# A change to a kernel

A Trainium2 kernel in raw Bass. Each change is traced through the code before it is run; then its result is given, and at the end why.

## The inputs

From the reference program:

~~~python
kernel_name = 'mk_recurrent_d2_jaxref_r8_72f45d'
~~~

The reference program's inputs, by name, type and shape:

~~~text
L0_attn_hidden_states: float32 [2, 1024, 256]
L0_attn_W_in: float32 [10304, 256]
L0_attn_conv_w: float32 [6144, 4]
L0_attn_conv_b: float32 [6144]
L0_attn_dt_bias: float32 [64]
L0_attn_A_log: float32 [64]
L0_attn_D: float32 [64]
L0_attn_norm_weight: float32 [4096]
L0_attn_W_out: float32 [256, 4096]
L0_ffn_SU_ug: float32 [256]
L0_ffn_SU_dp: float32 [1024]
L0_ffn_Wscale_ug: float32 [2048]
L0_ffn_Wscale_dp: float32 [256]
L0_ffn_W_up: float32 [1024, 256]
L0_ffn_W_gate: float32 [1024, 256]
L0_ffn_W_down: float32 [256, 1024]
L1_attn_Wq: float32 [256, 256]
L1_attn_bq: float32 [256]
L1_attn_Wk: float32 [256, 256]
L1_attn_bk: float32 [256]
L1_attn_Wv: float32 [256, 256]
L1_attn_bv: float32 [256]
L1_attn_Wo: float32 [256, 256]
L1_attn_bo: float32 [256]
L1_ffn_gate_w: float32 [16, 256]
L1_ffn_expert_gate_up: float32 [16, 352, 256]
L1_ffn_expert_down: float32 [16, 256, 176]
L1_ffn_shared_gate_up: float32 [1408, 256]
L1_ffn_shared_down: float32 [256, 704]
L1_ffn_shared_gate_vec: float32 [1, 256]
~~~

## The kernel

This version passes the check below. Parts that the changes do not touch are left out, as marked.

~~~python
import numpy as np
from contextlib import ExitStack
import concourse.bass as bass
from concourse import mybir
ACT = mybir.ActivationFunctionType
ALU = mybir.AluOpType
AX = mybir.AxisListType
F32 = mybir.dt.float32
F32R = mybir.dt.float32r
BF16 = mybir.dt.bfloat16
U32 = mybir.dt.uint32
P = 128
T = 2048
D = 256
# ... lines 15 to 19 left out
GX = GH * HP
INTER = H0 * HP
Q = 128
CPS = 1024 // Q
# ... lines 24 to 36 left out
    def bank(self, name, n=512, dt=F32):
# ... lines 38 to 47 left out
def from_one(eng, *sems, by=1):
    for sem in sems:
        eng.sem_inc(sem, by)
# ... lines 51 to 54 left out
def layernorm(nc, tag, X, x_dram, XH, XL, ident):
    with ExitStack() as ctx:
# ... lines 57 to 64 left out
        with nc.Block() as block:
# ... lines 66 to 76 left out
            def _(dve):
# ... lines 78 to 80 left out
                with dve.Fori(0, NT) as t:
# ... lines 82 to 94 left out
                with dve.Fori(0, NT // 2) as i:
# ... lines 96 to 104 left out
            def _(pe):
                from_one(pe, transposed)
                with pe.Fori(0, NT // 2) as i:
# ... lines 108 to 115 left out
            def _(act):
                with act.Fori(0, NT // 2) as i:
# ... lines 118 to 120 left out
def decay_tables(nc, w_dt, dt_bias, a_log, XH, XL, ident, TE1, TDT, TDTD, DCH, cs3):
    with ExitStack() as ctx:
# ... lines 123 to 135 left out
        with nc.Block() as block:
# ... lines 137 to 157 left out
            def _(pe):
# ... lines 159 to 165 left out
                with pe.Fori(0, NCH) as c:
# ... lines 167 to 172 left out
                for i in range(2):
                    pe.matmul(pd[i][:, :], last127[:, :],
                              TE1[:, :, :, :].rearrange("p g c h -> p (g c h)")[:, i * 512:(i + 1) * 512],
# ... lines 176 to 191 left out
            def _(dve):
# ... lines 193 to 200 left out
                then(dve.tensor_copy(wh[:, :, :], w[:, :, :]))
                then(dve.tensor_tensor(wl[:, :, :], w[:, :, :], wh[:, :, :].bitcast(F32), ALU.subtract))
                dve.wait_ge(a, 5)
                then(dve.tensor_scalar(aneg[:, :], aneg[:, :], -1.0, None, ALU.mult))
                then(dve.tensor_scalar(r[:, :], z[:, :], 0.0, None, ALU.max))
                then(dve.scalar_tensor_tensor(u[:, :], r[:, :], -2.0, z[:, :], ALU.mult, ALU.add))
                dve.wait_ge(a, 6)
                then(dve.tensor_scalar(u[:, :], e[:, :], 1.0, None, ALU.add))
                dve.wait_ge(a, 7)
                then(dve.tensor_scalar(z[:, :], u[:, :], 1.0, None, ALU.is_equal))
                then(dve.tensor_tensor(ln[:, :], ln[:, :], z[:, :], ALU.add))
                then(dve.scalar_tensor_tensor(u[:, :], u[:, :], -1.0, z[:, :], ALU.add, ALU.add))
                then(dve.reciprocal(u[:, :], u[:, :]))
                then(dve.tensor_tensor(e[:, :], e[:, :], ln[:, :], ALU.mult))
                then(dve.tensor_tensor(e[:, :], e[:, :], u[:, :], ALU.mult))
                then(dve.tensor_tensor(z[:, :], e[:, :], r[:, :], ALU.add))
                then(dve.memset(u[:, :], 1.0))
                then(dve.memset(u[:, :].rearrange("p (c q) -> p c q", q=Q)[:, :, 0:1], 0.0))
                then(dve.tensor_scalar(r[:, :], z[:, :], aneg[:, 0:1], None, ALU.mult))
                then(dve.tensor_tensor_scan(ln[:, :], u[:, :], r[:, :], 0.0, ALU.mult, ALU.add))
                cs_c = ln[:, :].rearrange("p (c q) -> p c q", q=Q)
                then(dve.tensor_tensor(r[:, :].rearrange("p (c q) -> p c q", q=Q),
                                       cs_c[:, :, Q - 1:Q].to_broadcast([P, NCH, Q]), cs_c, ALU.subtract))
                dve.wait_ge(a, 9)
                then(dve.tensor_copy(e[H0:P, :], z[H0:P, :]))
                then(dve.tensor_tensor(z[:, :], z[:, :], r[:, :], ALU.mult))
                then(dve.tensor_scalar(r[:, :].bitcast(U32), ln[:, :].bitcast(U32), 0xFFFF0000, None, ALU.bitwise_and))
                then(dve.tensor_tensor(ln[:, :], ln[:, :], r[:, :], ALU.subtract))
                then(dve.tensor_scalar(u[:, :].bitcast(U32), ln[:, :].bitcast(U32), 0xFFFF0000, None, ALU.bitwise_and))
                then(dve.tensor_tensor(ln[:, :], ln[:, :], u[:, :], ALU.subtract))
                with dve.Fori(0, NCH) as c:
                    dve.wait_ge(turned, c + 1)
                    dve.tensor_copy(st1[:, :], e[:, bass.ds(c * Q, Q)])
                    dve.tensor_copy(st2[:, :], z[:, bass.ds(c * Q, Q)]).then_inc(staged, 1)
                    dve.wait_ge(turned, c + 2)
                    for tab, at in ((TE1, 0), (TDT, 1), (TDTD, 2)):
                        last = dve.tensor_copy(tab[:, :, c, :],
                                               pt[:, at * H0:(at + 1) * H0].rearrange("p (g h) -> p g h", g=G0))
                    last.then_inc(kept, 1)
# ... lines 240 to 246 stand in the diff
          mask4, ident, TE1, TDT, TDTD, DCH, ACC):
    NIT = G0 * 2
    with ExitStack() as ctx:
        s = Scope(nc, ctx, "mix")
        w_raw = s.sb("w_raw", [P, KD, GX + 2 * N0 + GX])
        NXBC = GX + 2 * N0
        wx_hi, wx_lo = (s.sb(n, [P, KD, NXBC], F32R) for n in ("wx_hi", "wx_lo"))
        wg_hi, wg_lo = (s.sb(n, [P, 2, KD, GX], F32R) for n in ("wg_hi", "wg_lo"))
        wo_raw, wo = s.sb("wo_raw", [P, GX // P, D]), s.sb("wo", [P, 2, GX // P, D])
        xs = [[s.sb(f"xs{b}{part}", [P, KD, TB], F32R) for part in range(2)] for b in range(2)]
        cw, cb = s.sb("cw", [P, G0, NCT, 4]), s.sb("cb", [P, G0, NCT])
        nw, dsk = s.sb("nw", [P, INTER // P]), s.sb("dsk", [P, H0])
        xp = [s.sb(f"xp{j}", [P, TB + 3]) for j in range(2)]
        halo = s.sb("halo", [P, NCT, 3])
        cv = [s.sb(f"cv{j}", [P, NCT, TB]) for j in range(2)]
        cth = [s.sb(f"cth{j}", [P, TB]) for j in range(2)]
        xtok, xdt, xdtd, xd, sg, t1, y, gt = (
            [s.sb(f"{n}{j}", [P, GX]) for j in range(2)] for n in ("xtok", "xdt", "xdtd", "xd", "sg", "t1", "y", "gt"))
        btok = [s.sb(f"btok{j}", [P, N0]) for j in range(2)]
        lm = [s.sb(f"lm{j}", [P, GH, Q]) for j in range(2)]
        tg, junk, carry, decayed = (s.sb(n, [P, GX]) for n in ("tg", "junk", "carry", "decayed"))
        ss, rs = ([s.sb(f"{n}{j}", [P, 1]) for j in range(2)] for n in ("ss", "rs"))
        half, eps_sum, zero = s.sb("half", [P, 1]), s.sb("eps_sum", [P, 1]), s.sb("zero", [P, 1])
        rl = [s.sb(f"rl{j}", [27, GH, Q], BF16) for j in range(2)]
        ll = [s.sb(f"ll{j}", [27, Q], BF16) for j in range(2)]
        maskb, identb = s.sb("maskb", [P, 4 * Q], BF16), s.sb("identb", [P, P], BF16)
        pp, pxt, pmisc, pyos, pyd, pgt = (s.bank(n) for n in ("pp", "pxt", "pmisc", "pyos", "pyd", "pgt"))
        pd = s.bank("pd", 1024)
        tabs_in, const, made, self_v, made_v, halo_v = (
            s.sem(n) for n in ("tabs_in", "const", "made", "self_v", "made_v", "halo_v"))
        w_in_s, wx_split, wg_split, wo_split, pool_v = (
            s.sem(n) for n in ("w_in", "wx_split", "wg_split", "wo_split", "pool_v"))
        xs_in, cs_in = ([s.sem(f"{n}{j}") for j in range(2)] for n in ("xs_in", "cs_in"))
        (proj_done, xp_filled, pp_free, taps_done, cth_done, conv_done, xt_done, misc_done, d_done, gate_done,
         gt_done, op_done, yo_done, yd_done, s_done, xtok_ready, btok_ready, l_done, tg_done, sq_done, gts_done,
         m_done, sg_done, t1_done, t1x_done, y_done, z_done, carry_done, acc_done, xops_done, cd_done, rs_done) = (
            s.sem(n) for n in (
                "proj_done", "xp_filled", "pp_free", "taps_done", "cth_done", "conv_done", "xt_done", "misc_done",
                "d_done", "gate_done", "gt_done", "op_done", "yo_done", "yd_done", "s_done", "xtok_ready",
                "btok_ready", "l_done", "tg_done", "sq_done", "gts_done", "m_done", "sg_done", "t1_done", "t1x_done",
                "y_done", "z_done", "carry_done", "acc_done", "xops_done", "cd_done", "rs_done"))
        masks_f, rows_f, ones_f = junk, y[0], xp[0]
        hi_v, lo_v = (a.rearrange("(k p) t -> p k t", p=P) for a in (xs_hi, xs_lo))
        def heads(ap, it, j):
            flat = ap[:, :, :, :].rearrange("p g (b s) h -> p (g b) (s h)", b=2)
            return flat[:, it, j * GH:(j + 1) * GH].unsqueeze(2).to_broadcast([P, GH, HP])
        def by_head(ap):
            return ap[:, :].rearrange("p (h c) -> p h c", h=GH)
# ... lines 295 to 305 stand in the diff
                sp.dma_start(cw[:, :, :, :], conv_w).then_inc(tabs_in, 16)
                sp.dma_start(cb[:, :, :], conv_b).then_inc(tabs_in, 16)
                sp.dma_start(nw[:, :], norm_w).then_inc(tabs_in, 16)
                sp.dma_start(dsk[:, :], d_skip.partition_broadcast(P)).then_inc(tabs_in, 16)
                sp.dma_start(masks_f[:, :], mask4).then_inc(const, 16)
                sp.dma_start(rows_f[0:27, :], sel_rows[:, 0:512]).then_inc(const, 16)
                sp.dma_start(y[1][0:27, :], sel_rows[:, 512:1024]).then_inc(const, 16)
                sp.dma_start(ones_f[0:27, 0:Q], one_rows).then_inc(const, 16)
                def load_weights(it):
                    sp.dma_start(w_raw[:, :, :], w_in[it // 2]).then_inc(w_in_s, 16)
                    sp.dma_start(wo_raw[:, :, :], w_out[it // 2]).then_inc(w_in_s, 16)
                def load_xs(it, blk):
                    at = bass.ds((it % 2) * (T // 2) + blk * TB, TB)
                    sp.dma_start(xs[blk][0][:, :, :].bitcast(F32), hi_v[:, :, at]).then_inc(xs_in[blk], 16)
                    sp.dma_start(xs[blk][1][:, :, :].bitcast(F32), lo_v[:, :, at]).then_inc(xs_in[blk], 16)
                def load_cs(it, j):
                    g, at = it // 2, bass.ds((it % 2) * (T // 2) + j * Q, Q)
                    sp.dma_start(rl[j % 2][0:3, :, :], cs3[:, bass.ds(g * GH, GH), at]).then_inc(cs_in[j % 2], 16)
                    for i in range(3):
                        sp.dma_start(ll[j % 2][3 + i * GH:3 + (i + 1) * GH, :],
                                     cs3[i, bass.ds(g * GH, GH), at]).then_inc(cs_in[j % 2], 16)
                load_weights(0)
                load_xs(0, 0)
                load_xs(0, 1)
# ... lines 330 to 336 stand in the diff
                        if j == 1:
                            sp.wait_ge(wo_split, it + 1)
                            sp.wait_ge(wg_split, it + 1)
                            sp.wait_ge(wx_split, it + 1)
                            load_weights(it + 1)
                        if j == 5:
                            sp.wait_ge(gate_done, it * CPS + 5)
                            load_xs(it + 1, 0)
                    if not last:
                        sp.wait_ge(gate_done, it * CPS + 9)
                        load_xs(it + 1, 1)
                iterations(sp, body)
            @block.gpsimd
            def _(pool):
                from_one(pool, xops_done, t1x_done)
                from_one(pool, rs_done, by=2)
                def split_x(it):
                    pool.wait_ge(w_in_s, 32 * (it + 1))
                    pool.tensor_tensor(wx_hi[:, :, :], w_raw[:, :, 0:NXBC], zero[:, :].unsqueeze(2).to_broadcast([P, KD, NXBC]), ALU.add).then_inc(pool_v, 1)
                    pool.wait_ge(pool_v, 2 * it + 1)
                    pool.tensor_tensor(wx_lo[:, :, :], w_raw[:, :, 0:NXBC], wx_hi[:, :, :].bitcast(F32),
                                       ALU.subtract).then_inc(wx_split, 1)
                def split_g(it):
                    pool.wait_ge(w_in_s, 32 * (it + 1))
                    pool.tensor_tensor(wg_hi[:, it % 2, :, :], w_raw[:, :, NXBC:], zero[:, :].unsqueeze(2).to_broadcast([P, KD, GX]), ALU.add).then_inc(pool_v, 1)
                    pool.wait_ge(pool_v, 2 * it + 2)
                    pool.tensor_tensor(wg_lo[:, it % 2, :, :], w_raw[:, :, NXBC:], wg_hi[:, it % 2, :, :].bitcast(F32),
                                       ALU.subtract).then_inc(wg_split, 1)
                    pool.tensor_tensor(wo[:, it % 2, :, :], wo_raw[:, :, :],
                                       nw[:, bass.ds((it // 2) * (GX // P), GX // P)].unsqueeze(2).to_broadcast([P, GX // P, D]),
                                       ALU.mult).then_inc(wo_split, 1)
                pool.memset(half[:, :], -0.5).then_inc(self_v, 1)
                pool.memset(eps_sum[:, :], 4 * EPS * GX).then_inc(self_v, 1)
                pool.wait_ge(tabs_in, 64)
                pool.tensor_scalar(nw[:, :], nw[:, :], float(GX) ** 0.5, None, ALU.mult).then_inc(self_v, 1)
                pool.memset(zero[:, :], 0.0).then_inc(self_v, 1)
                pool.wait_ge(self_v, 4)
# ... lines 374 to 402 stand in the diff
                            pool.tensor_tensor(by_head(xd[o]), by_head(xtok[o]),
                                               dsk[:, bass.ds((it // 2) * GH, GH)].unsqueeze(2).to_broadcast([P, GH, HP]),
                                               ALU.mult).then_inc(xops_done, 1)
                            pool.wait_ge(xops_done, c8 + sl + 1)
                        if not last and sl == 3:
                            pool.wait_ge(proj_done, it * 12 + 12)
                            split_x(it + 1)
                        if not last and sl == 5:
                            pool.wait_ge(gate_done, c8)
                            pool.wait_ge(acc_done, c8)
                            split_g(it + 1)
                iterations(pool, body)
            @block.tensor
            def _(pe):
                from_one(pe, d_done, gate_done, gt_done, op_done, yd_done, xt_done, misc_done, yo_done, s_done)
                def project(m, wait_m, ct, blk):
                    pe.wait_ge(pp_free, wait_m)
                    for k in range(KD):
                        cols = slice(ct * P, (ct + 1) * P)
                        last_mm = matmul3(pe, pp[:, :], wx_hi[:, k, cols], wx_lo[:, k, cols], xs[blk][0][:, k, :],
                                          xs[blk][1][:, k, :], k == 0, k == KD - 1)
                    last_mm.then_inc(proj_done, 1)
                pe.wait_ge(wx_split, 1)
                pe.wait_ge(xs_in[0], 32)
                for ct in range(NCT):
# ... lines 428 to 440 stand in the diff
                        if sl < CPS:
# ... lines 442 to 457 stand in the diff
                            for h in range(GH):
                                last_mm = pe.matmul(pyd[:, h * HP:(h + 1) * HP], lm[j % 2][:, h, :],
                                                    xdt[j % 2][:, h * HP:(h + 1) * HP], start=True, stop=True)
                            last_mm.then_inc(yd_done, 1)
# ... lines 462 to 468 stand in the diff
                                last_mm = pe.matmul(bank, identb[:, :], maskb[:, :], start=False, stop=True)
                            last_mm.then_inc(d_done, 1)
                        if 0 <= j < CPS - 1:
                            pe.wait_ge(btok_ready, c8 + j + 1)
                            if j:
                                pe.wait_ge(t1_done, c7 + j)
                            else:
                                pe.wait_ge(t1_done, c7)
                            pe.matmul(pyos[:, :], btok[j % 2][:, :], xdtd[j % 2][:, :], start=True, stop=True).then_inc(s_done, 1)
                        if sl < CPS:
                            if sl == 0:
# ... lines 480 to 497 stand in the diff
                            last_mm.then_inc(gt_done, 1)
                        def tile(m, ct, blk):
                            if m == 0:
                                pe.wait_ge(xs_in[1], 32 * (it + 1))
                            if m == NCT:
                                pe.wait_ge(wx_split, it + 2)
                                pe.wait_ge(xs_in[0], 32 * (it + 2))
# ... lines 505 to 518 stand in the diff
                            tile(*t)
                iterations(pe, body)
            @block.scalar
            def _(act):
                from_one(act, xtok_ready, btok_ready, l_done, tg_done, sq_done, gts_done)
                def fill(it, done, m, ct, blk, g):
                    act.wait_ge(proj_done, done + 1)
                    if it is not None or ct >= 2:
                        act.wait_ge(taps_done, done - 1)
                    act.activation(xp[m % 2][:, 3:], pp[:, :], ACT.Copy).then_inc(xp_filled, 1)
                    if m < NCT and it is not None:
                        act.wait_ge(yd_done, it * CPS + 1)
                    elif it is not None:
                        act.wait_ge(s_done, it * (CPS - 1) + 5)
                    act.activation(cv[blk][:, ct, :], pp[:, :], ACT.Identity, bias=cb[:, g, ct:ct + 1],
                                   scale=cw[:, g, ct, 3:4]).then_inc(pp_free, 1)
                def squash(it, done, m, ct, blk):
                    act.wait_ge(taps_done, done + 1)
                    if it is not None or ct >= 2:
                        act.wait_ge(conv_done, done - 1)
                    act.activation(cth[m % 2][:, :], cv[blk][:, ct, :], ACT.Tanh).then_inc(cth_done, 1)
                act.wait_ge(made, 1)
                for ct in range(NCT):
# ... lines 542 to 573 stand in the diff
                        for m, ct, blk in tiles:
                            squash(it, it * 12 + 6 + m, m, ct, blk)
                iterations(act, body)
            @block.vector
            def _(dve):
                from_one(dve, m_done, sg_done, y_done, z_done, acc_done, t1_done, carry_done)
                dve.wait_ge(tabs_in, 64)
                dve.tensor_scalar(cw[:, :, :, :], cw[:, :, :, :], 0.5, None, ALU.mult).then_inc(made_v, 1)
                dve.tensor_scalar(cb[:, :, :], cb[:, :, :], 0.5, None, ALU.mult).then_inc(made_v, 1)
                dve.memset(ACC[:, :, :], 0.0).then_inc(made_v, 1)
                dve.wait_ge(const, 64)
                dve.tensor_copy(maskb[:, :], masks_f[:, :]).then_inc(made_v, 1)
                dve.tensor_copy(identb[:, :], ident[:, :]).then_inc(made_v, 1)
                for o in range(2):
                    dve.tensor_copy(ll[o][:, :], ones_f[0:27, 0:Q]).then_inc(made_v, 1)
                    dve.tensor_copy(rl[o][:, 0:4, :].rearrange("p h l -> p (h l)"), y[0][0:27, :]).then_inc(made_v, 1)
                    dve.tensor_copy(rl[o][:, 4:8, :].rearrange("p h l -> p (h l)"), y[1][0:27, :]).then_inc(made_v, 1)
                dve.wait_ge(made_v, 11)
                dve.memset(halo[:, :, :], 0.0).then_inc(made, 1)
                dve.wait_ge(made, 1)
                def taps(done, m, ct, blk, g):
                    o, c = m % 2, cv[blk][:, ct, :]
                    if blk == 0:
                        dve.memset(xp[o][:, 0:3], 0.0).then_inc(halo_v, 1)
                    else:
                        dve.tensor_copy(xp[o][:, 0:3], halo[:, ct, :]).then_inc(halo_v, 1)
                    dve.wait_ge(halo_v, 4 * done + 1)
                    dve.wait_ge(xp_filled, done + 1)
                    dve.wait_ge(pp_free, done + 1)
                    for i, k in enumerate((2, 1)):
                        dve.scalar_tensor_tensor(c, xp[o][:, k:k + TB], cw[:, g, ct, k:k + 1], c, ALU.mult,
                                                 ALU.add).then_inc(halo_v, 1)
                        dve.wait_ge(halo_v, 4 * done + 2 + i)
                    dve.tensor_copy(halo[:, ct, :], xp[o][:, TB:]).then_inc(halo_v, 1)
                    dve.scalar_tensor_tensor(c, xp[o][:, 0:TB], cw[:, g, ct, 0:1], c, ALU.mult, ALU.add).then_inc(taps_done, 1)
                    dve.wait_ge(halo_v, 4 * done + 4)
                def finish(done, m, ct, blk):
                    c = cv[blk][:, ct, :]
                    dve.wait_ge(cth_done, done + 1)
                    dve.scalar_tensor_tensor(c, cth[m % 2][:, :], 1.0, c, ALU.add, ALU.mult).then_inc(conv_done, 1)
                for ct in range(NCT):
# ... lines 615 to 634 stand in the diff
                            dve.tensor_tensor(y[o][:, :], y[o][:, :], sg[o][:, :], ALU.mult).then_inc(z_done, 1)
# ... lines 636 to 647 stand in the diff
                            dve.wait_ge(btok_ready, c8 + sl + 1)
                            dve.tensor_tensor(lm[o][:, :, :], lm[o][:, :, :],
# ... lines 650 to 667 stand in the diff
                        for m, ct, blk in tiles:
                            finish(it * 12 + 6 + m, m, ct, blk)
                iterations(dve, body)
def fold_ffn0(nc, wug, wd, su_ug, su_dp, wscale_ug, wscale_dp, h128, wug_dram, wd_dram):
    KI = HID0 // P
    with ExitStack() as ctx:
        s = Scope(nc, ctx, "fold")
        w_in, w_out = s.sb("w_in", [P, KD, 2 * HID0]), s.sb("w_out", [P, KD, 2 * HID0])
        d_in, d_out = s.sb("d_in", [P, KI, D]), s.sb("d_out", [P, KI, D])
        had = s.sb("had", [P, 2, P])
        su, sd = s.sb("su", [P, KD]), s.sb("sd", [P, KI])
        sc_ug, sc_dp = s.sb("sc_ug", [P, 2 * HID0]), s.sb("sc_dp", [P, D])
        ps = [s.bank(f"ps{i}") for i in range(4)]
        ld, made, mm, used, stored = (s.sem(n) for n in ("ld", "made", "mm", "used", "stored"))
        NU = KD * 4
        with nc.Block() as block:
            @block.sync
            def _(sp):
                sp.dma_start(w_in[:, :, :], wug.rearrange("(k p) n -> p k n", p=P)).then_inc(ld, 16)
                sp.dma_start(d_in[:, :, :], wd.rearrange("(k p) n -> p k n", p=P)).then_inc(ld, 16)
                sp.dma_start(had[:, 0, :], h128).then_inc(ld, 16)
                sp.dma_start(su[:, :], su_ug).then_inc(ld, 16)
                sp.dma_start(sd[:, :], su_dp).then_inc(ld, 16)
                sp.dma_start(sc_ug[:, :], wscale_ug.partition_broadcast(P)).then_inc(ld, 16)
                sp.dma_start(sc_dp[:, :], wscale_dp.partition_broadcast(P)).then_inc(ld, 16)
                sp.wait_ge(used, NU)
                sp.dma_start(wug_dram.rearrange("(k p) n -> p k n", p=P), w_out[:, :, :]).then_inc(stored, 16)
                sp.wait_ge(used, NU + KI)
                sp.dma_start(wd_dram.rearrange("(k p) n -> p k n", p=P), d_out[:, :, :]).then_inc(stored, 16)
                sp.wait_ge(stored, 32)
            @block.vector
            def _(dve):
                dve.wait_ge(ld, 112)
                dve.tensor_scalar(had[:, 1, :], had[:, 0, :], -1.0, None, ALU.mult).then_inc(made, 1)
                dve.tensor_scalar(su[:, :], su[:, :], 1.0 / D ** 0.5, None, ALU.mult).then_inc(made, 1)
                dve.tensor_scalar(sd[:, :], sd[:, :], 0.5 / HID0 ** 0.5, None, ALU.mult).then_inc(made, 1)
                dve.wait_ge(made, 3)
                for u in range(NU):
                    k, n = divmod(u, 4)
# ... lines 707 to 733 left out
def glu(nc, tag, hid, wgu, wd, XH, XL, OUT, cw3=None, sel=None):
    NB = T // TB
    UPI = 2 * NB
    with ExitStack() as ctx:
# ... lines 738 to 760 left out
        with nc.Block() as block:
            @block.sync
            def _(sp):
                with sp.Fori(0, NI) as i:
# ... lines 765 to 773 left out
            def _(pool):
# ... lines 775 to 796 left out
                def body(i, last):
                    lo_parts(i * UPI + 1, units()[:NB + 1])
                    if not last:
                        cut_tile(i + 1, 0)
                    lo_parts(i * UPI + 1, units()[NB + 1:])
                    if not last:
                        cut_tile(i + 1, 1)
                with pool.Fori(0, NI - 1) as i:
                    body(i, False)
                body(NI - 1, True)
            @block.tensor
            def _(pe):
# ... lines 809 to 832 left out
                def body(i):
                    gate_up(i, *us[0])
                    for u in range(1, UPI):
                        gate_up(i, *us[u])
                        down(i, *us[u - 1])
                    down(i, *us[-1])
                with pe.Fori(0, NI) as i:
                    body(i)
            @block.scalar
            def _(act):
# ... lines 843 to 851 left out
                with act.Fori(0, NI) as i:
# ... lines 853 to 856 left out
            def _(dve):
# ... lines 858 to 876 left out
                with dve.Fori(0, NI) as i:
# ... lines 878 to 912 left out
        before = s.sb("before", [P, E, E])
# ... lines 914 to 1094 left out
def attention(nc, q3, k3, V, a_sum, a_total, ident, mask_kq):
# ... lines 1096 to 1113 left out
    with ExitStack() as ctx:
# ... lines 1115 to 1135 left out
        def groups(eng, step):
            for a in range(AHEAD):
                step(0, a, lambda lag: a >= lag, a)
            with eng.Fori(1, GROUPS - 1) as i:
                for a in range(AHEAD):
                    step(i, a, lambda lag: True, i * AHEAD + a)
            for a in range(AHEAD):
                step(GROUPS - 1, a, lambda lag: a < lag, (GROUPS - 1) * AHEAD + a)
        with nc.Block() as block:
            @block.sync
            def _(sp):
# ... lines 1147 to 1154 left out
                def step(i, a, has, n):
                    if has(0):
                        if not isinstance(n, int):
                            sp.wait_ge(st_done, NE * (n - AHEAD + 1))
                        load(n, a)
                    if has(2):
                        m, o = n - 2, a % 2
                        if not isinstance(n, int) or n >= 4:
# ... lines 1163 to 1174 left out
            def _(pe):
                pe.wait_ge(made, 1)
                def step(i, a, has, n):
                    later = not isinstance(n, int) or n > 0
                    if has(0):
                        pe.wait_ge(loaded[a], 16 * LOADS * (i + 1))
                    for k in range(QT):
# ... lines 1182 to 1193 left out
                        for g, (kt, half, q0, q1, _) in enumerate(EXPS if has(2) else ()):
# ... lines 1195 to 1199 left out
                            if g >= 3 or not isinstance(n, int) or n > 2:
# ... lines 1201 to 1207 left out
                        if has(1) and k == 3:
                            if not isinstance(n, int) or n > 1:
# ... lines 1210 to 1212 left out
                        for kt, half, q0, q1, at in SUMS[SHARE[k]:SHARE[k + 1]] if has(3) else ():
                            m = n - 3
                            if kt == 0:
# ... lines 1216 to 1218 left out
                                if not isinstance(n, int) or n > 3:
# ... lines 1220 to 1228 left out
            def _(dve):
# ... lines 1230 to 1238 left out
                def step(i, a, has, n):
                    if has(0):
# ... lines 1241 to 1248 left out
                        if not isinstance(n, int) or n > 0:
# ... lines 1250 to 1260 left out
            def _(act):
# ... lines 1262 to 1266 left out
                def step(i, a, has, n):
                    for k in range(QT):
                        for g, (kt, half, q0, q1, at) in enumerate(EXPS if has(2) else ()):
# ... lines 1270 to 1273 left out
                            if g == 0 and (not isinstance(n, int) or n > 3):
# ... lines 1275 to 1278 left out
                        if has(3) and k == 5:
                            keep(n - 3, (a + 1) % 2, 0, isinstance(n, int) and n < 5)
                        if has(1) and k == 3:
                            b = (a - 1) % AHEAD
                            if not isinstance(n, int) or n > AHEAD:
# ... lines 1284 to 1291 left out
def attention_out(nc, wo, bo, a_sum, a_total, r_total, S1):
    NB = T // TB
    with ExitStack() as ctx:
# ... lines 1295 to 1299 left out
        py = [s.bank(f"py{a}") for a in range(4)]
# ... lines 1301 to 1303 left out
        with nc.Block() as block:
            @block.sync
            def _(sp):
# ... lines 1307 to 1309 left out
                sp.dma_start(w[:, :, :], wo.rearrange("(k p) n -> p k n", p=P)).then_inc(ld, 16)
# ... lines 1311 to 1366 left out
def build(nc, x, w_dt, w_in, conv_w, conv_b, dt_bias, a_log, d_skip, norm_w, w_out, wug0, wd0, su_ug, su_dp,
          wscale_ug, wscale_dp, wqk, wv, bqk, bv, wo, bo, w_route, wgu1, wd1, c_ident, c_mask4, c_mask_qk,
# ... lines 1369 to 1377 left out
    with ExitStack() as top:
# ... lines 1379 to 1418 left out
        attention_out(nc, wo, bo, a_sum, a_total, r_total, S1)
        combine(nc, "sum1", X, S1, F1)
        transfer(nc, "out", [(out.rearrange("(n p) d -> p n d", p=P), X[:, :, :])])
def lay_out(i):
# ... lines 1423 to 1453 left out
    return dict(
# ... lines 1455 to 1467 left out
        wo=c(a1["Wo"].T), bo=a1["bo"],
# ... lines 1469 to 1483 left out
~~~

## The check

Each version is built for the chip and then run in the instruction-level simulator with its race detector on. The run must end, and the outputs must be finite and agree with the reference within bounds. A version can fail by a data race, a semaphore race, a deadlock, NaN or inf, wrong values, a read of memory that it has not written, or a refusal by the build. The simulator fills memory that was never written with NaN and refuses most reads of bytes that still belong to an earlier tile.

## Change 1, to the kernel above

~~~diff
--- before.py
+++ after.py
@@ -240,7 +240,7 @@
                 for i in range(2):
                     dve.wait_ge(mm, 5 + i)
                     dve.tensor_copy(DCH[:, :, :, :].rearrange("p g c h -> p (g c h)")[:, i * 512:(i + 1) * 512], pd[i][:, :])
-TILES_AT = {0: (0, 1), 1: (2, 3), 2: (4, 5), 4: (6,), 5: (7, 8), 6: (9, 10), 7: (11,)}
+TILES_AT = {0: (0,), 1: (1, 2), 2: (3, 4, 5), 4: (6,), 5: (7, 8), 6: (9, 10), 7: (11,)}
 NX = 4
 CT_B, CT_C, NCT = 4, 5, 6
 def mixer(nc, w_in, conv_w, conv_b, d_skip, norm_w, w_out, xs_hi, xs_lo, cs3, sel_rows, one_rows,
@@ -295,11 +295,19 @@
         def tiles_of(slot):
             return [(m, m % NCT, 1 if m < NCT else 0) for m in TILES_AT.get(slot, ())]
         def slots(last):
-            return [(sl, [t for t in tiles_of(sl) if not (last and t[0] >= NCT)]) for sl in range(CPS + 2)]
+            return [(sl, [t for t in tiles_of(sl) if not (last and t[0] >= NCT)]) for sl in range(CPS + 2 * last)]
         def iterations(eng, body):
-            with eng.Fori(0, NIT - 1) as it:
+            body(0, False)
+            with eng.Fori(1, NIT - 1) as it:
                 body(it, False)
             body(NIT - 1, True)
+        def chunk(it, slot, lag):
+            j = slot - lag
+            if j < 0:
+                return (it, -1) if isinstance(it, int) and it == 0 else (it - 1, j + CPS)
+            return it, j if j < CPS else -1
+        def counts(it):
+            return it * CPS + 1, it * (CPS - 1) + 1
         with nc.Block() as block:
             @block.sync
             def _(sp):
@@ -330,7 +338,7 @@
                 sp.wait_ge(made, 1)
                 def body(it, last):
                     for j in range(CPS):
-                        sp.wait_ge(d_done, it * CPS + 1 + max(0, j - 1))
+                        sp.wait_ge(d_done, it * CPS + j)
                         load_cs(it, j)
                         if last:
                             continue
@@ -374,29 +382,31 @@
                 split_x(0)
                 split_g(0)
                 def body(it, last):
-                    c8, c7 = it * CPS + 1, it * (CPS - 1) + 1
                     for sl, _ in slots(last):
-                        j = sl - 1
-                        if 1 <= j < CPS:
+                        jt, j = chunk(it, sl, 1)
+                        c8, c7 = counts(jt)
+                        if j > 0:
                             if j < CPS - 1:
                                 pool.wait_ge(carry_done, c7 + j)
-                                pool.tensor_tensor(by_head(decayed), by_head(carry), heads(DCH, it, j),
+                                pool.tensor_tensor(by_head(decayed), by_head(carry), heads(DCH, jt, j),
                                                    ALU.mult).then_inc(cd_done, 1)
                             pool.wait_ge(t1_done, c7 + j)
                             pool.tensor_tensor(t1[j % 2][:, :], t1[j % 2][:, :], xd[j % 2][:, :], ALU.add).then_inc(t1x_done, 1)
-                        j = sl - 2
-                        if 0 <= j < CPS:
+                        jt, j = chunk(it, sl, 2)
+                        c8, c7 = counts(jt)
+                        if j >= 0:
                             pool.wait_ge(sq_done, c8 + j + 1)
-                            pool.wait_ge(acc_done, c8 + max(0, j - 1))
+                            pool.wait_ge(acc_done, c8 + j - 1)
                             pool.tensor_tensor(rs[j % 2][:, :], ss[j % 2][:, :], eps_sum[:, :], ALU.add).then_inc(rs_done, 1)
                             pool.wait_ge(rs_done, 2 * (c8 + j) + 1)
                             pool.tensor_tensor(rs[j % 2][:, :], rs[j % 2][:, :], half[:, :], ALU.pow).then_inc(rs_done, 1)
+                        c8, c7 = counts(it)
                         if sl < CPS:
                             o = sl % 2
                             pool.wait_ge(xtok_ready, c8 + sl + 1)
                             pool.wait_ge(s_done, c7 + max(0, sl - 1))
-                            pool.wait_ge(yd_done, c8 + max(0, sl - 1))
-                            pool.wait_ge(y_done, c8 + max(0, sl - 1))
+                            pool.wait_ge(yd_done, c8 + sl - 1)
+                            pool.wait_ge(y_done, c8 + sl - 1)
                             pool.tensor_tensor(by_head(xdt[o]), by_head(xtok[o]), heads(TDT, it, sl), ALU.mult)
                             if sl < CPS - 1:
                                 pool.tensor_tensor(by_head(xdtd[o]), by_head(xtok[o]), heads(TDTD, it, sl), ALU.mult)
@@ -428,13 +438,14 @@
                     project(ct, ct, ct, 0)
                 pe.wait_ge(made, 1)
                 def body(it, last):
-                    c8, c7 = it * CPS + 1, it * (CPS - 1) + 1
                     def at(j):
                         return cv[j // 4], slice((j % 4) * Q, (j % 4 + 1) * Q), j % 2
                     for sl, tiles in slots(last):
-                        live = min(sl + 1, CPS)
-                        j = sl - 1
-                        if 1 <= j < CPS:
+                        a8, a7 = counts(it)
+                        live = a8 + min(sl + 1, CPS)
+                        jt, j = chunk(it, sl, 1)
+                        c8, c7 = counts(jt)
+                        if j > 0:
                             c, cols, o = at(j)
                             pe.wait_ge(carry_done, c7 + j)
                             pe.matmul(pyos[:, :], c[:, CT_C, cols], carry[:, :], start=True, stop=True).then_inc(yo_done, 1)
@@ -442,16 +453,18 @@
                             c, cols, o = at(sl)
                             if sl % 4 == 0:
                                 pe.wait_ge(conv_done, it * 12 + (6 if sl == 0 else 12))
-                            pe.wait_ge(gts_done, c8 + max(0, sl - 2))
+                            pe.wait_ge(xtok_ready, a8 + sl)
+                            if j >= 0:
+                                pe.wait_ge(gts_done, a8 + sl - 2)
                             for k in range(NX):
                                 last_mm = pe.transpose(pxt[:, k * P:(k + 1) * P], c[:, k, cols], ident[:, :])
                             last_mm.then_inc(xt_done, 1)
-                            pe.wait_ge(btok_ready, c8 + sl)
-                            pe.wait_ge(m_done, c8 + sl)
+                            pe.wait_ge(btok_ready, a8 + sl)
+                            pe.wait_ge(m_done, a8 + sl)
                             pe.transpose(pmisc[:, 0:N0], c[:, CT_B, cols], ident[:, :])
                             pe.matmul(pmisc[:, N0:N0 + Q], c[:, CT_B, cols], c[:, CT_C, cols], start=True,
                                       stop=True).then_inc(misc_done, 1)
-                        if 0 <= j < CPS:
+                        if j >= 0:
                             pe.wait_ge(m_done, c8 + j + 1)
                             pe.wait_ge(xops_done, c8 + j + 1)
                             pe.wait_ge(y_done, c8 + j)
@@ -462,7 +475,7 @@
                         if sl < CPS:
                             o = sl % 2
                             pe.wait_ge(cs_in[o], 64 * (it * 4 + sl // 2 + 1))
-                            pe.wait_ge(l_done, c8 + sl)
+                            pe.wait_ge(l_done, a8 + sl)
                             for i in range(2):
                                 bank = pd[:, i * 512:(i + 1) * 512]
                                 pe.matmul(bank, ll[o][:, :], rl[o][:, 4 * i:4 * i + 4, :], start=True, stop=False)
@@ -480,18 +493,20 @@
                                 pe.wait_ge(wg_split, it + 1)
                             if sl == 4:
                                 pe.wait_ge(xs_in[1], 32 * (it + 1))
-                            pe.wait_ge(acc_done, c8 + max(0, sl - 2))
-                            pe.wait_ge(sg_done, c8 + sl)
+                            if j >= 0:
+                                pe.wait_ge(acc_done, a8 + sl - 2)
+                            pe.wait_ge(sg_done, a8 + sl)
                             b = sl // 4
                             rows = slice((sl % 4) * Q, (sl % 4 + 1) * Q)
                             for k in range(KD):
                                 last_mm = matmul3(pe, pgt[:, :], xs[b][0][:, k, rows], xs[b][1][:, k, rows],
                                                   wg_hi[:, it % 2, k, :], wg_lo[:, it % 2, k, :], k == 0, k == KD - 1)
                             last_mm.then_inc(gate_done, 1)
-                        j = sl - 2
-                        if 0 <= j < CPS:
+                        jt, j = chunk(it, sl, 2)
+                        c8, c7 = counts(jt)
+                        if j >= 0:
                             pe.wait_ge(z_done, c8 + j + 1)
-                            pe.wait_ge(xtok_ready, c8 + live)
+                            pe.wait_ge(xtok_ready, live)
                             pe.wait_ge(gts_done, c8 + j)
                             for k in range(NX):
                                 last_mm = pe.transpose(pxt[:, k * P:(k + 1) * P], y[j % 2][:, k * P:(k + 1) * P], ident[:, :])
@@ -505,14 +520,14 @@
                             project(m, it * 12 + 6 + m, ct, blk)
                         if tiles:
                             tile(*tiles[0])
-                        if 0 <= j < CPS:
+                        if j >= 0:
                             pe.wait_ge(gts_done, c8 + j + 1)
-                            pe.wait_ge(sg_done, c8 + live)
+                            pe.wait_ge(sg_done, live)
                             pe.wait_ge(acc_done, c8 + j)
                             if j == 0:
-                                pe.wait_ge(wo_split, it + 1)
+                                pe.wait_ge(wo_split, jt + 1)
                             for k in range(NX):
-                                last_mm = pe.matmul(pgt[:, 0:D], gt[j % 2][:, k * P:(k + 1) * P], wo[:, it % 2, k, :],
+                                last_mm = pe.matmul(pgt[:, 0:D], gt[j % 2][:, k * P:(k + 1) * P], wo[:, jt % 2, k, :],
                                                     start=k == 0, stop=k == NX - 1)
                             last_mm.then_inc(op_done, 1)
                         for t in tiles[1:]:
@@ -542,32 +557,33 @@
                     fill(None, ct, ct, ct, 0, 0)
                     squash(None, ct, ct, ct, 0)
                 def body(it, last):
-                    c8, c7 = it * CPS + 1, it * (CPS - 1) + 1
                     for sl, tiles in slots(last):
                         o = sl % 2
-                        j = sl - 2
+                        c8, c7 = counts(it)
                         if sl < CPS:
                             act.wait_ge(xt_done, c8 + sl + 1)
-                            act.wait_ge(xops_done, c8 + max(0, sl - 1))
+                            act.wait_ge(xops_done, c8 + sl - 1)
                             act.activation(xtok[o][:, :], pxt[:, :], ACT.Copy).then_inc(xtok_ready, 1)
                             act.wait_ge(misc_done, c8 + sl + 1)
                             act.wait_ge(s_done, c7 + max(0, sl - 1))
                             act.activation(btok[o][:, :], pmisc[:, 0:N0], ACT.Copy).then_inc(btok_ready, 1)
                             act.wait_ge(d_done, c8 + sl + 1)
-                            act.wait_ge(yd_done, c8 + max(0, sl - 1))
+                            act.wait_ge(yd_done, c8 + sl - 1)
                             act.activation(lm[o][:, :, :].rearrange("p h l -> p (h l)"), pd[:, :], ACT.Exp).then_inc(l_done, 1)
-                        if 0 <= j < CPS:
-                            act.wait_ge(z_done, c8 + j + 1)
-                            act.wait_ge(rs_done, 2 * (c8 + max(0, j - 1)))
-                            act.wait_ge(sq_done, c8 + j)
+                        jt, j = chunk(it, sl, 2)
+                        j8, _ = counts(jt)
+                        if j >= 0:
+                            act.wait_ge(z_done, j8 + j + 1)
+                            act.wait_ge(rs_done, 2 * (j8 + j - 1))
+                            act.wait_ge(sq_done, j8 + j)
                             act.activation(junk[:, :], y[j % 2][:, :], ACT.Square, accum_out=ss[j % 2][:, :]).then_inc(sq_done, 1)
                         if sl < CPS:
                             act.wait_ge(gate_done, c8 + sl + 1)
                             act.wait_ge(sg_done, c8 + sl)
                             act.activation(tg[:, :], pgt[:, :], ACT.Tanh, scale=0.5).then_inc(tg_done, 1)
-                        if 0 <= j < CPS:
-                            act.wait_ge(gt_done, c8 + j + 1)
-                            act.wait_ge(op_done, c8 + max(0, j - 1))
+                        if j >= 0:
+                            act.wait_ge(gt_done, j8 + j + 1)
+                            act.wait_ge(op_done, j8 + j - 1)
                             act.activation(gt[j % 2][:, :], pxt[:, :], ACT.Copy).then_inc(gts_done, 1)
                         for m, ct, blk in tiles:
                             fill(it, it * 12 + 6 + m, m, ct, blk, (it if m < NCT else it + 1) // 2)
@@ -615,20 +631,20 @@
                     taps(ct, ct, ct, 0, 0)
                     finish(ct, ct, ct, 0)
                 def body(it, last):
-                    c8, c7 = it * CPS + 1, it * (CPS - 1) + 1
                     for sl, tiles in slots(last):
-                        j = sl - 1
+                        jt, j = chunk(it, sl, 1)
+                        c8, c7 = counts(jt)
                         o = j % 2
-                        if 0 <= j < CPS:
+                        if j >= 0:
                             if j:
                                 dve.wait_ge(yo_done, c7 + j)
-                                dve.wait_ge(y_done, c8 + max(0, j - 1))
-                                dve.tensor_tensor(by_head(t1[o]), by_head(pyos), heads(TE1, it, j), ALU.mult).then_inc(t1_done, 1)
+                                dve.wait_ge(y_done, c8 + j - 1)
+                                dve.tensor_tensor(by_head(t1[o]), by_head(pyos), heads(TE1, jt, j), ALU.mult).then_inc(t1_done, 1)
                                 dve.wait_ge(t1x_done, c7 + j)
                             dve.wait_ge(xops_done, c8 + j + 1)
                             dve.wait_ge(yd_done, c8 + j + 1)
-                            dve.wait_ge(gt_done, c8 + max(0, j - 1))
-                            dve.wait_ge(sq_done, c8 + max(0, j - 1))
+                            dve.wait_ge(gt_done, c8 + j - 1)
+                            dve.wait_ge(sq_done, c8 + j - 1)
                             dve.tensor_tensor(y[o][:, :], pyd[:, :], (t1 if j else xd)[o][:, :], ALU.add).then_inc(y_done, 1)
                             dve.wait_ge(y_done, c8 + j + 1)
                             dve.wait_ge(sg_done, c8 + j + 1)
@@ -636,12 +652,13 @@
                         if 0 <= j < CPS - 1:
                             dve.wait_ge(s_done, c7 + j + 1)
                             if j:
-                                dve.wait_ge(cd_done, it * (CPS - 2) + j)
+                                dve.wait_ge(cd_done, jt * (CPS - 2) + j)
                                 dve.tensor_tensor(carry[:, :], decayed[:, :], pyos[:, :], ALU.add).then_inc(carry_done, 1)
                             else:
                                 dve.wait_ge(yo_done, c7)
                                 dve.wait_ge(carry_done, c7)
                                 dve.tensor_copy(carry[:, :], pyos[:, :]).then_inc(carry_done, 1)
+                        c8, c7 = counts(it)
                         if sl < CPS:
                             o = sl % 2
                             dve.wait_ge(l_done, c8 + sl + 1)
@@ -650,18 +667,19 @@
                                               pmisc[:, N0:N0 + Q].unsqueeze(1).to_broadcast([P, GH, Q]),
                                               ALU.mult).then_inc(m_done, 1)
                             dve.wait_ge(tg_done, c8 + sl + 1)
-                            dve.wait_ge(z_done, c8 + max(0, sl - 1))
+                            dve.wait_ge(z_done, c8 + sl - 1)
                             dve.scalar_tensor_tensor(sg[o][:, :], tg[:, :], 1.0, pgt[:, :], ALU.add, ALU.mult).then_inc(sg_done, 1)
                         def tap(m, ct, blk):
                             taps(it * 12 + 6 + m, m, ct, blk, (it if m < NCT else it + 1) // 2)
                         if tiles:
                             tap(*tiles[0])
-                        j = sl - 2
-                        if 0 <= j < CPS:
+                        jt, j = chunk(it, sl, 2)
+                        c8, c7 = counts(jt)
+                        if j >= 0:
                             dve.wait_ge(op_done, c8 + j + 1)
                             dve.wait_ge(rs_done, 2 * (c8 + j + 1))
                             dve.wait_ge(acc_done, c8 + j)
-                            row = ACC[:, (it % 2) * CPS + j, :]
+                            row = ACC[:, (jt % 2) * CPS + j, :]
                             dve.scalar_tensor_tensor(row, pgt[:, 0:D], rs[j % 2][:, 0:1], row, ALU.mult, ALU.add).then_inc(acc_done, 1)
                         for t in tiles[1:]:
                             tap(*t)
~~~

### Trace

**Step 1: hunks in order.**
- `TILES_AT`: tiles 0–5 move to slots 0, 1 and 2 as 1 + 2 + 3. Touches `pp`, `xp`, `cth`, `cv`.
- `slots`, `iterations`, `chunk`, `counts`: non-last bodies have 8 slots, the last has 10. Body 0 is unrolled, and lagged chunks of it-1 run in slots 0 and 1.
- SP: the `d_done` wait before `load_cs` (`rl`, `ll`).
- Pool: the lagged `t1`/`decayed`/`rs` work uses `jt`; `xdt` waits change.
- PE: `a8` for the current chunk, `c8` for the lagged one. Touches `pyos`, `pxt`, `pmisc`, `pyd`, `pd`, `pgt`, `wo[jt % 2]`.
- ACT: `xtok`, `btok`, `lm`, `ss`, `gt` waits.
- DVE: `t1`, `y`, `carry`, `sg`, the `ACC` row by `jt`.

**Step 2: is each chunk run once?** `pd` is 1024 = GH·Q, so GH = 8; CPS = 8. Body 0: slot 0 lag 1 gives -1, slot 1 gives 0, slot 7 gives 6. Body 1: slot 0 gives (0,7) at lag 1 and (0,6) at lag 2; slot 1 gives (0,7) at lag 2. Last body: slot 8 gives 7 and 6, slot 9 gives -1 and 7. `it` there is an int but not 0, so its slots 0 and 1 drain the previous iteration. Every chunk occurs once.

**Step 3: counter form.** With global chunk n = 8·it + sl and one initial increment from `from_one`, chunk n finished means n+2. So c8+sl+1 is chunk n, c8+sl is n-1, c8+sl-1 is n-2. The smallest value in the first body is 0 (`c8 + sl - 1` at sl 0, `c8 + j - 1` at j 0, `a8 + sl - 2` at sl 1). The `a8 + sl - 2` waits are guarded by `if j >= 0`, so -1 never arises. No negative wait is formed.

**Step 4: SP.** `d_done, it * CPS + j` is n, i.e. chunk n-2's matmuls have read `rl[j % 2]`. That is the previous user of the buffer. At it=1, j=0 the value is 8: initial 1 plus 7, chunk 6. Two loads on one `cs_in` never overlap, since d of n-2 itself waited for its 64.

Slot 0 of `it` now issues yo(7), which reads `c[:, CT_C, cols]` from `cv[1]`, and from the same slot on tiles 0–5 refill `cv[1]`, one `ct` each. ACT's fill has `act.wait_ge(yd_done, it * CPS + 1)`: 9 at it=1, met only by yd(7). On PE, yo(7) is issued before yd(7), as are chunk 7's transposes. The Trainium skill's tensor engine page states that MATMULs start and complete in program order, so that wait covers yo(7). For `cv[0]`, `s_done, it * (CPS - 1) + 5` means s(3), behind yo(3) in slot 4. Both hold.

**Step 6: `pyos` and `carry` over the boundary.** yo(7) waits `carry_done` c7(jt)+7: carry(6) has read `pyos`. t1(7) reads it in DVE slot 0. s(0) of `it` in slot 1 takes `pe.wait_ge(t1_done, c7)`, initial 1 plus 7·it, which includes t1(7). DVE overwrites `carry` at j=0 after `yo_done, c7`, so yo(7) has read it. `cd_done` gets 6 per iteration without an initial one; `jt * (CPS - 2) + j` agrees. Pool's `decayed` at j=1 waits for carry(0), later than the old `decayed` read.

**Step 7: `pxt`.** In slot sl the last writers were xt(n-1) and gt(n-3). `xtok_ready, a8 + sl` is chunk n-1; `gts_done, a8 + sl - 2` = n-1 is chunk n-3. At it=1, sl=0: 7 means chunk 5, whose transpose was in slot 7. For it=0, sl=0 nothing was written. gt(n-2) then waits `xtok_ready, live`, a8+sl+1 for chunk n; in slots 8 and 9 `live` stays a8+8. No PE write meets an ACT read.

**Step 8: `pgt`.** Gate(n) waits acc of n-3 and sg of n-1; the only op written since the earlier gate is op(n-3). Op(n-2) waits `sg_done, live`, so ACT's tanh and DVE's sg of chunk n are past. DVE's acc follows `op_done`, and the next gate waits on it. `pyd` has `y_done, c8 + j`, `pd` has `l_done, a8 + sl`, `pmisc` has `btok_ready` and `m_done`.

**Step 9: double buffers.** `xdtd[0]` at sl=0: `s_done, c7` covers s(6) of it-1; at sl=1 the old chunk 7 had no s. `xdt` and `xd` have `yd_done` and `y_done` of n-2. `btok` is the same by `s_done`. `lm` has `yd_done` n-2. `ss`: `rs_done` 2·(j8+j-1) is chunk m-2 with 2 per chunk and 2 initially. `gt` has `op_done` m-2, `y` has gt and sq of m-2, `sg` has `z_done` n-2, `rs` has `acc_done` m-2, `t1` has `y_done` m-2.

**Step 10: weights.** Could `split_g(it + 1)` overwrite `wo` at parity it-1, still read in slots 0 and 1? It runs at slot 5 behind `acc_done, c8` with c8 reset to `counts(it)`, so all op and acc of it-1 are done. PE reads `wo[:, jt % 2, ...]` and waits `wo_split, jt + 1` at j=0. `split_x` waits `proj_done` it·12+12: six prologue tiles plus tiles 0–5, finished in slot 2.

**Step 11: three tiles in slot 2, and deadlock.** ACT fills 3, 4, 5, then squashes; fill(5) needs taps(3), which DVE runs first. squash(5) needs finish(3), whose own wait is only for cth(3). PE's project(4) needs `pp_free` of tile 3, and ACT fills it after gts, which PE's gt stage precedes. In slot 0, ACT's fill waits yd(7), earlier on PE than tile 0. PE's `conv_done` it·12+6 needs tile 11, finished at DVE slot 7 with nothing of slot 0 in its way. Tile 0's `xs_in[1]` comes from SP after `gate_done` it·8+9 = gate(7), PE slot 7. In slot 0 DVE's t1(7) needs yo(7), pool's t1x(7) needs t1(7), y(7) needs t1x and yd. No cycle appears.

**Step 12: values and rows.** `heads(..., jt, j)`, the `ACC` row `(jt % 2) * CPS + j` and `wo` all use the lagged iteration; `xdt`, `xdtd` and `dsk` use `it`. DVE resets `c8` before the current-chunk part. Inside the Fori `it - 1` is at least 0. No operand changes engine or memory.

**Step 13: weighing.** No fault was found. The riskiest new access is yo(7) reading `cv[1]`, which the fills of tiles 0–5 overwrite, closed by `act.wait_ge(yd_done, it * CPS + 1)`. What remains is how the builder lowers `it - 1` expressions. The forecast is that the version passes.

Verdict before the run: it passes the check (chance of passing: 87 in 100).

### Result

The version passed the check.

## Why change 1 passed

A near version failed with a data race:

~~~text
PsumBankConflict: PSUM bank conflict (core 0): PE WRITE(mix_pxt) and the earlier Activation READ(mix_pxt) both use PSUM bank 1, partitions 0-31, and nothing orders them: the earlier instruction is Activation instruction #100 and engine PE is only synchronized with Activation instructions through #99.
Prior Instruction I-3925 : ACT Activation wait:S[mix_xops_done]>=0 out=[dt.float32@mix_xtok0_set:[[512, 128], [1, 512]]] in=[dt.float32@mix_pxt_set:[[512, 128], [1, 512]], 0, 1, 0] func=ActivationFunctionType.Copy  update:S[mix_xtok_ready]++1
[cut]
~~~

From that version to this one:

~~~diff
--- before.py
+++ after.py
@@ -454,4 +454,5 @@
                             if sl % 4 == 0:
                                 pe.wait_ge(conv_done, it * 12 + (6 if sl == 0 else 12))
+                            pe.wait_ge(xtok_ready, a8 + sl)
                             if j >= 0:
                                 pe.wait_ge(gts_done, a8 + sl - 2)
~~~

The tight place is PE's `xt` transpose into `pxt` against ACT's `xtok` copy of the previous chunk.

Before the change, two things covered it. From slot 2 on, the gt stage waited for `xtok_ready` through `live`. In slot 0, which held tiles 0 and 1, `project` for tile 1 waited on `pp_free` from tile 0's fill, and ACT issues that fill after copying chunk 0. Slot 1, with tiles 2 and 3, covered chunk 1's copy in the same way.

`TILES_AT = {0: (0,), ...}` leaves one tile in slot 0. Its `project` waits only for an older fill, and body 0 has no gt stage there. The next `xt`, at slot 1, is then held only by `gts_done, a8 + sl - 2`, which is 0. `pe.wait_ge(xtok_ready, a8 + sl)` asks for 2 at that point: the initial increment plus chunk 0's copy.

The near version lacks only that line. Its message names ACT reading `mix_pxt` into `xtok0` after `wait:S[mix_xops_done]>=0`. That value fits only `it` 0, slot 0, since `c8 + sl - 1` is 0 there. PE is ordered only through #99, one short of the copy, #100. The PE side is likely chunk 1's transpose; the cut message does not print it.

The deciding rule is in the message and the Trainium skill's PSUM page alike: two engines on one bank and quadrant must be ordered.

The trace in hindsight. The forecast was right. Step 7 decided it: it quoted `xtok_ready, a8 + sl` as chunk n-1 and concluded "No PE write meets an ACT read"; at `it` 0, slot 1 that value is 2, which covers chunk 0's copy. It did not say that moving tile 1 out of slot 0 made this wait the only cover. Step 13 ranked `cv[1]` as the riskiest access instead; its closing line, `yd_done, it * CPS + 1`, recounts correctly as 9 at `it` 1. The doubt about how the builder lowers `it - 1` is settled for the simulator by the pass; a chip was not run. No step rested on a left-out line.

To carry over. When work is moved between pipeline slots or the first iteration is peeled, recheck each reused PSUM bank in the slots where the lagged stage is absent. A moved tile may have carried, through another semaphore, the only wait that ordered PE behind ACT's read.
